# A change to a kernel

A Trainium2 kernel in raw Bass. Each change is traced through the code before it is run; then its result is given, and at the end why.

## The inputs

From the reference program:

~~~python
kernel_name = 'mk_seq_postln_d1_jaxref_r8_02c4b4'
_drawn_inputs = setup_inputs
def setup_inputs(seed: int=0):
    np.random.seed(seed)
    _w = jnp.asarray
    def _L0_attn_setup():
        import jax, jax.numpy as jnp
        import numpy as np
        DIM = 128
        HEADS = 16
        DIM_HEAD = DIM // HEADS
        LATENT = DIM // 4
        SCALE = DIM_HEAD ** (-0.5)
        key = jax.random.key(seed)
        ks = jax.random.split(key, 8)
        B, S = (2, 256)
        init = lambda k, shape, fan_in: jax.random.normal(k, shape, jnp.float32) * fan_in ** (-0.5)
        return {'x': jax.random.normal(ks[0], (B, S, DIM), jnp.float32), 'Wq': init(ks[1], (DIM, DIM), DIM), 'bq': jnp.zeros((DIM,), jnp.float32), 'Wl': init(ks[2], (DIM, LATENT), DIM), 'bl': jnp.zeros((LATENT,), jnp.float32), 'Wk': init(ks[3], (LATENT, DIM), LATENT), 'bk': jnp.zeros((DIM,), jnp.float32), 'Wv': init(ks[4], (LATENT, DIM), LATENT), 'bv': jnp.zeros((DIM,), jnp.float32), 'Wo': init(ks[5], (DIM, DIM), DIM), 'bo': jnp.zeros((DIM,), jnp.float32)}
    _L0_attn_in = _L0_attn_setup()
    def _L0_ffn_setup():
        import jax, jax.numpy as jnp
        import numpy as np
        B, L, H, E, FF, C = (4, 256, 128, 8, 512, 2)
        key = jax.random.key(seed)
        ks = jax.random.split(key, 6)
        s = 0.02
        return {'x': jax.random.normal(ks[0], (B, L, H), dtype=jnp.float32), 'Wg': jax.random.normal(ks[1], (H, E), dtype=jnp.float32) * s, 'W1': jax.random.normal(ks[2], (E, H, FF), dtype=jnp.float32) * s, 'b1': jnp.zeros((E, FF), dtype=jnp.float32), 'W2': jax.random.normal(ks[3], (E, FF, H), dtype=jnp.float32) * s, 'b2': jnp.zeros((E, H), dtype=jnp.float32)}
    _L0_ffn_in = _L0_ffn_setup()
    _d = {'L0_attn_x': _L0_attn_in['x'], 'L0_attn_Wq': _L0_attn_in['Wq'], 'L0_attn_bq': _L0_attn_in['bq'], 'L0_attn_Wl': _L0_attn_in['Wl'], 'L0_attn_bl': _L0_attn_in['bl'], 'L0_attn_Wk': _L0_attn_in['Wk'], 'L0_attn_bk': _L0_attn_in['bk'], 'L0_attn_Wv': _L0_attn_in['Wv'], 'L0_attn_bv': _L0_attn_in['bv'], 'L0_attn_Wo': _L0_attn_in['Wo'], 'L0_attn_bo': _L0_attn_in['bo'], 'L0_ffn_Wg': _L0_ffn_in['Wg'], 'L0_ffn_W1': _L0_ffn_in['W1'], 'L0_ffn_b1': _L0_ffn_in['b1'], 'L0_ffn_W2': _L0_ffn_in['W2'], 'L0_ffn_b2': _L0_ffn_in['b2']}
    _x0 = _d['L0_attn_x']
    _d['L0_attn_x'] = jax.random.normal(jax.random.fold_in(jax.random.key(seed), 1), (16, 256, 128), dtype=_x0.dtype)
    del _x0
    return _d
def setup_inputs(seed=0):
    import zlib
    import numpy as np
    out = dict(_drawn_inputs(seed))
    spreads = {'L0_attn_bq': (0.0, 0.436),
     'L0_attn_bl': (0.0, 0.1),
     'L0_attn_bk': (0.0, 0.8),
     'L0_attn_bv': (0.0, 0.1),
     'L0_attn_bo': (0.0, 0.1),
     'L0_ffn_b1': (0.0, 0.427),
     'L0_ffn_b2': (0.0, 0.1)}
    factors = {}
    for name, (base, spread) in spreads.items():
        noise = np.random.default_rng([zlib.crc32(name.encode()), seed]).standard_normal(out[name].shape)
        drawn = base * np.exp(spread * noise) if base else spread * noise
        out[name] = jnp.asarray(drawn.astype(out[name].dtype))
    for name, factor in factors.items():
        out[name] = (out[name] * factor).astype(out[name].dtype)
    return out
~~~

## The kernel

This version passes the check below. Parts that the changes do not touch are left out, as marked.

~~~python
from contextlib import ExitStack
import concourse.bass as bass
from concourse import mybir
P = 128
ALU = mybir.AluOpType
ACT = mybir.ActivationFunctionType
AX = mybir.AxisListType.X
F32 = mybir.dt.float32
F32R = mybir.dt.float32r
BF16 = mybir.dt.bfloat16
F16 = mybir.dt.float16
I32 = mybir.dt.int32
U32 = mybir.dt.uint32
BATCHES, SEQ, D = 16, 256, 128
HEADS, DH, LATENT = 16, 8, 32
EXPERTS, FF = 8, 512
TOKENS = BATCHES * SEQ
CAPACITY = TOKENS * 2 // EXPERTS
TILES = TOKENS // P
PAIRS = BATCHES // 2
NPART = TILES * EXPERTS
SCALE = DH ** -0.5
EPS = 1e-5
NR = NG = 4
TERMS = 3
GATED = D + EXPERTS
CHUNKS = CAPACITY // P
SEARCH_STEPS = 12
FBLK = FF // P
SPARSE = EXPERTS - 1
DENSE = SPARSE
WINDOW = 3
SEARCH_UNITS, PRODUCT_UNITS = 3, (8, 6)
GROUPS = [(0, 2), (2, SPARSE - 2)]
HOT_TILES = [16, 4]
HOT_PARTS = [TILES // tiles for tiles in HOT_TILES]
EARLY_TURN = (1, 6)
BLOCKS = [[(0, 2)], [(2, 4), (6, SPARSE - 6)]]
TURN_CHUNK = 3
ID_BASE = TOKENS // 2
ALL_HEADS = BATCHES * HEADS
LEAD = 14
AFTER_PV = LEAD + HEADS + 2
PREP_AT = {"xT": -6, "k": -4, "q": -1, "v": 25, "xg": 18}
MAX_AT = 5
TAIL_AT = {"norm": 3, "oT": 6, "y": 10}
STATS_AT, RAW_AT = 12, 2
SLOTS, LOAD_X_AT = 3, 4
N_PERMS = 4 * 2
PREP_STEPS = 2 * HEADS
def schedule():
    at = {}
    for p in range(1, PAIRS):
        for job, step in PREP_AT.items():
            at.setdefault(PREP_STEPS * (p - 1) + (step if p > 1 else max(step, 0)), []).append((job, p))
    for m in range(BATCHES * NG):
        at.setdefault(NR * m + MAX_AT, []).append(("max", m))
    for b in range(BATCHES):
        for job, step in TAIL_AT.items():
            at.setdefault(HEADS * b + AFTER_PV + step, []).append((job, b))
    return at
JOBS_AT = schedule()
PROLOGUE = [(job, 0) for job in PREP_AT]
NUMBER = {job: n for n, job in enumerate(PROLOGUE + [job for step in sorted(JOBS_AT) for job in JOBS_AT[step]])}
STEPS = AFTER_PV + HEADS * (BATCHES - 1) + STATS_AT + 1
class Count:
    def __init__(self):
        self.value = 0
    def next(self):
        self.value += 1
        return self.value
def head_of(r, gg):
    return 2 * NG * (r // 2) + 2 * gg + r % 2
def post_ln_layer(nc, x, Wq, bq, Wl, bl, Wk, bk, Wv, bv, Wo, bo, Wg, W1, b1, W2, b2, out):
    with ExitStack() as ctx:
        def sb(name, shape, dt=F32):
            return ctx.enter_context(nc.sbuf_tensor(name, shape, dt))
        def psum(name, shape):
            return ctx.enter_context(nc.psum_tensor(name, shape, F32))
        def sem(name):
            return ctx.enter_context(nc.semaphore(name))
        q_split = nc.dram_tensor("q_split", [2, NR, 1 + TERMS, DH, NG, 2, SEQ], F32, kind="Internal").ap()
        k_split = nc.dram_tensor("k_split", [2, NR, 1 + TERMS, DH, NG, 2, SEQ], F32, kind="Internal").ap()
        x1_table = nc.dram_tensor("x1_table", [TOKENS, GATED], F32, kind="Internal").ap()
        summed = nc.dram_tensor("summed", [TOKENS, D], F32, kind="Internal").ap()
# ... lines 86 to 114 left out
        k_hi, k_lo = sb("k_hi", [P, 2 * SEQ], F32R), sb("k_lo", [P, 2 * SEQ], F32R)
        q_hi, q_lo = sb("q_hi", [P, 2 * SEQ], F32R), sb("q_lo", [P, 2 * SEQ], F32R)
        v_stage = sb("v_stage", [P, 4, D])
        v_ones = sb("v_ones", [P, 2, 2, HEADS, 32])
        q_stack = sb("q_stack", [P, SLOTS, NR, NG, SEQ], F32R)
        k_stack = sb("k_stack", [P, 2, NG, 2, SEQ], F32R)
        row_max = sb("row_max", [P, NG, 2 * NR])
        shift_t = sb("shift_t", [2 * NR, NG, P], F32R)
        probs = sb("probs", [P, 8, 2 * SEQ])
        oT_raw = sb("oT_raw", [P, 2, SEQ])
        den = sb("den", [P, 2 * HEADS])
        o_nat, oT = sb("o_nat", [P, 2, D]), sb("oT", [P, SEQ])
        stats = sb("stats", [P, TILES, 6])
        mean2, gap, square = sb("mean2", [P, TILES]), sb("gap", [P, TILES]), sb("square", [P, TILES])
# ... lines 129 to 136 left out
        k_half_in = [sem(f"k_half_in{b}") for b in range(2)]
        zeros_set, blocks_out, padding_set = sem("zeros_set"), [sem(f"blocks_out{i}") for i in range(2)], sem("padding_set")
        x_in = [sem(f"x_in{p}") for p in range(PAIRS)]
        job_full, job_free = [sem(f"job_full{i}") for i in range(2)], [sem(f"job_free{i}") for i in range(2)]
# ... lines 141 to 143 left out
        wo_scaled, bo_summed, bo_ready = sem("wo_scaled"), sem("bo_summed"), sem("bo_ready")
        hi_done, k_hi_done, q_hi_done = sem("hi_done"), sem("k_hi_done"), sem("q_hi_done")
        k_cut, q_cut = sem("k_cut"), sem("q_cut")
        k_stored, q_stored = sem("k_stored"), sem("q_stored")
        k_first, q_first = ([sem(f"{name}_first{b}") for b in range(2)] for name in "kq")
        q_in, k_in = [sem(f"q_in{i}") for i in range(SLOTS)], [sem(f"k_in{i}") for i in range(2)]
        shift_in = [sem(f"shift_in{i}") for i in range(NG)]
        first_full, first_free = sem("first_full"), sem("first_free")
        second_full, exp_done = sem("second_full"), sem("exp_done")
# ... lines 153 to 183 left out
        def by_group(flat):
            return [flat[:, TILES * 32 * first:TILES * 32 * (first + n)].rearrange("p (t e s) -> p t e s", t=TILES, e=n)
                    for first, n in GROUPS]
        hot_a = by_group(probs[:].bitcast(F16).rearrange("p a b -> p (a b)"))
        hT = sb("hT", [P, 2, FBLK, 512])
        hot_b = by_group(hT[:].bitcast(F16).rearrange("p a b c -> p (a b c)"))
# ... lines 190 to 193 left out
        gates = sb("gates", [P, 2, CHUNKS])
        taken_t = (k_hi[:].bitcast(F32), q_hi[:].bitcast(F32))
        y_sum = kq_full[:].rearrange("p s (c d) -> p s c d", c=4)
        y_out = v_ones[:].rearrange("p s j h c -> p (s j h c)").rearrange("p (s k d) -> p s k d", s=2, k=CHUNKS)
        dense_w1, dense_w2 = v_stage[:].rearrange("p a b -> p (a b)"), xT[:].rearrange("p (c d) -> p c d", c=FBLK)
        dense_h, dense_x = probs[:, 0:FBLK], probs[:, FBLK]
        window_h = (k_lo[:].bitcast(F32), q_lo[:].bitcast(F32), oT_raw[:].rearrange("p s i -> p (s i)"), kq_full[:, 0])
        window_x = kq_full[:, 1]
        window_turn, window_up, window_down = banks[:, 4], (banks[:, 0], banks[:, 1], banks[:, 2], banks[:, 0]), banks[:, 1]
# ... lines 203 to 224 left out
        turned, turned_copied = sem("turned"), sem("turned_copied")
        up_full, gelu_done = sem("up_full"), sem("gelu_done")
        down_full, y_summed, y_made = sem("down_full"), sem("y_summed"), sem("y_made")
        scattered = [sem(f"scattered{e}") for e in range(EXPERTS)]
        f_in = [sem(f"f_in{i}") for i in range(4)]
        f_statted, f_averaged, f_rooted = sem("f_statted"), sem("f_averaged"), sem("f_rooted")
        f_inverted, f_biased, f_out = sem("f_inverted"), sem("f_biased"), sem("f_out")
        f_done, f_done_too = sem("f_done"), sem("f_done_too")
        SCATTERED = 16 * CHUNKS
        SPARSE_BLOCKS, DENSE_BLOCKS = 2 * SPARSE, TILES // 4 - WINDOW
        assert 2 * DENSE_BLOCKS <= SPARSE_BLOCKS
        block = ctx.enter_context(nc.Block())
        def product_of(first, n):
            at = {0: ps_second[:, 0, 0:64], 2: ps_second[:, 1, 0:128], 6: ps_second[:, 0, 64:128]}[first]
            return at[0:32 * n, 0:32 * n]
        def bank_of(job):
            return ps_job[:, NUMBER[job] % 2]
        def last_free(engine, job):
            if NUMBER[job] >= 2:
                engine.wait_ge(job_free[NUMBER[job] % 2], NUMBER[job] // 2)
        def made(engine, job):
            engine.wait_ge(job_full[NUMBER[job] % 2], NUMBER[job] // 2 + 1)
        def copied_out(engine, job):
            engine.wait_ge(job_free[NUMBER[job] % 2], NUMBER[job] // 2 + 1)
        x_tiled = x.rearrange("b (s p) d -> p (b s) d", p=P)
        summed_rows = summed.rearrange("(t p) d -> p t d", p=P)
        out_rows = out.rearrange("b (s p) d -> p (b s) d", p=P)
        N_WEIGHTS, N_LATE, N_EXPERTS, N_BLOCKS = 8, 3, 2, 3
        BY_DVE = 2
        QT = TILES // 4
        @block.sync
        def _(sp):
            sp.dma_start(rows[:, 0:4, 0:D], x_tiled[:, 0:4]).then_inc(x_in[0], 16)
            for dst, src in ((wl[:], Wl), (bl_col[0:LATENT], bl.unsqueeze(1)), (wk_nat[:], Wk),
                             (wv[LATENT:LATENT + 1], bv.unsqueeze(0))):
                sp.dma_start(dst, src).then_inc(weights_in, 16)
            def write_blocks(ring):
                block_of = lambda split, first, last: split[ring, :, 0, first:last].rearrange("r d g s i -> r (d g s i)")
                sp.dma_start(block_of(q_split, 0, DH), probs[0:NR * 2 * DH, 0:2]).then_inc(blocks_out[ring], 16)
                sp.dma_start(block_of(k_split, 1, DH), probs[0:NR * 2 * (DH - 1), 0:2]).then_inc(blocks_out[ring], 16)
                sp.dma_start(block_of(k_split, 0, 1), probs[0:NR * 2, 2:4]).then_inc(blocks_out[ring], 16)
            sp.wait_ge(zeros_set, 2)
            write_blocks(0)
            sp.dma_start(rows[:, 4:8, 0:D], x_tiled[:, 4:8]).then_inc(x_in[1], 16)
            late_loads = [(bo_all[:], bo.unsqueeze(0).to_broadcast([P, D])), (wo, Wo), (wg[:], Wg)]
            assert len(late_loads) == N_LATE
            for dst, src in late_loads:
                sp.dma_start(dst, src).then_inc(late_in, 16)
            for b in range(2):
                cols = slice(b * SEQ, (b + 1) * SEQ)
                for hi, lo_, hi_sem, cut_sem, first, dram, hi_terms in (
                        (k_hi, k_lo, k_hi_done, k_cut, k_first, k_split, (1, 3)),
                        (q_hi, q_lo, q_hi_done, q_cut, q_first, q_split, (1, 2))):
                    sp.wait_ge(hi_sem, 1)
                    for t in hi_terms:
                        sp.dma_start(dram[0, :, t, :, :, b].rearrange("r d g i -> r (d g) i"),
                                     hi[:, cols].bitcast(F32)).then_inc(first[b], 16)
                    sp.wait_ge(cut_sem, 1)
                    sp.dma_start(dram[0, :, 6 - sum(hi_terms), :, :, b].rearrange("r d g i -> r (d g) i"),
                                 lo_[:, cols].bitcast(F32)).then_inc(first[b], 16)
            def load_shift(m):
                b, r = divmod(m, NR)
                copied_out(sp, ("max", m))
                sp.dma_start(q_stack[32 * r:32 * r + 1, b % SLOTS, r].rearrange("p g i -> p (g i)").bitcast(F32),
                             shift_t[:, r].bitcast(F32)).then_inc(shift_in[r], 16)
            def load_w1(e, side):
                sp.dma_start(w1_buf[:, side], W1[e]).then_inc(w1_in[side], 16)
            def load_w2(e, side):
                sp.dma_start(w2_buf[:, side], W2[e].rearrange("(c f) h -> f c h", f=P)).then_inc(w2_in[side], 16)
            write_blocks(1)
            expert_loads = [(b2_all[:], b2.rearrange("e h -> (e h)").unsqueeze(0).to_broadcast([P, EXPERTS * D])),
                            (b1_rows[:], b1.rearrange("e (c f) -> (e c) f", f=P))]
            for m in range(BATCHES * NG):
                load_shift(m)
            for dst, src in expert_loads:
                sp.dma_start(dst, src).then_inc(experts_in, 16)
            for side in range(2):
                load_w1(side, side)
                load_w2(side, side)
            sp.wait_ge(v_ready, 2 * BATCHES)
            sp.dma_start(dense_w1, W1[DENSE]).then_inc(dense_w_in, 16)
            made(sp, ("v", PAIRS - 1))
            sp.dma_start(dense_w2, W2[DENSE].rearrange("(c f) h -> f c h", f=P)).then_inc(dense_w_in, 16)
            sp.wait_ge(rows_scaled, TILES)
            sp.dma_start(summed.rearrange("(t p) d -> p t d", p=P), rows[:, :, 0:D]).then_inc(sum_out, 16)
            sp.wait_ge(gates_made, 1)
            sp.dma_start(x1_table.rearrange("(t p) d -> p t d", p=P), rows[:]).then_inc(table_out, 16)
            for e in range(2, SPARSE):
                sp.wait_ge(up_full, 8 * (e - 1))
                load_w1(e, e % 2)
                sp.wait_ge(down_full, 2 * (e - 1))
                load_w2(e, e % 2)
            for e in range(SPARSE):
                sp.wait_ge(scattered[e], SCATTERED)
            for q in range(4):
                sp.dma_start(acc[:, q * QT:(q + 1) * QT], summed_rows[:, q * QT:(q + 1) * QT]).then_inc(f_in[q], 16)
            for q in range(4):
                sp.wait_ge(f_done, (QT - BY_DVE) * (q + 1))
                sp.wait_ge(f_done_too, BY_DVE * (q + 1))
                sp.dma_start(out_rows[:, q * QT:(q + 1) * QT], xc_all[:, q * QT:(q + 1) * QT]).then_inc(f_out, 16)
            sp.wait_ge(f_out, 64)
        @block.gpsimd
        def _(pool):
# ... lines 328 to 333 left out
            g.memset(eps_col[:], EPS).then_inc(consts_set, 1)
            g.memset(probs[:, 0:2], 0.0).then_inc(zeros_set, 1)
            g.memset(probs[0:4 * NR, 2:4], 1.0).then_inc(zeros_set, 1)
            g.memset(v_ones[:], 0.0).then_inc(hi_done, 1)
            pool.wait_ge(hi_done, 2)
            for i in range(2):
                at = i * (DH + 1) + DH
                ins = g.memset(v_ones[:, :, :, i::2, at:at + 1], 1.0)
            ins.then_inc(consts_set, 1)
            def split(p):
                for job, full, hi, lo_, hi_sem, cut_sem, stored, dram, hi_terms in (
                        ("k", k_full, k_hi, k_lo, k_hi_done, k_cut, k_stored, k_split, (1, 3)),
                        ("q", q_full, q_hi, q_lo, q_hi_done, q_cut, q_stored, q_split, (1, 2))):
                    copied_out(pool, (job, p))
                    if p == 1:
                        for b in range(2):
                            pool.wait_ge((k_first if job == "k" else q_first)[b], 16 * TERMS)
                    elif p:
                        pool.wait_ge(stored, 16 * TERMS * (p - 1))
                    g.tensor_copy(hi[:], full).then_inc(hi_sem, 1)
                    pool.wait_ge(hi_sem, p + 1)
                    g.tensor_tensor(lo_[:], full, hi[:].bitcast(F32), ALU.subtract).then_inc(cut_sem, 1)
                    if p == 0:
                        continue
# ... lines 358 to 362 left out
                    if p >= 2 and job == "q":
                        for b in (2 * p - 4, 2 * p - 3):
                            pool.wait_ge(q_in[b % SLOTS], 16 * NR * (b // SLOTS + 1))
                    for t in hi_terms:
                        g.dma_start(dram[p % 2, :, t].rearrange("r d g s i -> r (d g s i)"),
                                    hi[:].bitcast(F32)).then_inc(stored, 16)
                    pool.wait_ge(cut_sem, p + 1)
                    g.dma_start(dram[p % 2, :, 6 - sum(hi_terms)].rearrange("r d g s i -> r (d g s i)"),
                                lo_[:].bitcast(F32)).then_inc(stored, 16)
            def load_k(p):
                if p >= 2:
                    pool.wait_ge(second_full, 2 * HEADS * (p - 1))
                if p == 1:
                    pool.wait_ge(blocks_out[1], 16 * N_BLOCKS)
                pool.wait_ge(k_stored, 16 * TERMS * p)
                g.dma_start(k_stack[:, p % 2].rearrange("p g s i -> p (g s i)").bitcast(F32),
                            k_split[p % 2].rearrange("r t d g s i -> (r t d) (g s i)")).then_inc(k_in[p % 2], 16)
            def load_q(b):
                if b == 2:
# ... lines 382 to 384 left out
                if b < 2:
                    pool.wait_ge(q_first[b], 16 * TERMS)
                else:
                    pool.wait_ge(q_stored, 16 * TERMS * (b // 2))
                for r in range(NR):
                    g.dma_start(q_stack[32 * r:32 * r + 32, b % SLOTS, r].bitcast(F32),
                                q_split[b // 2 % 2, r, :, :, :, b % 2].rearrange("t d g i -> (t d) g i")
                                ).then_inc(q_in[b % SLOTS], 16)
            def copy_v(b):
                side = b % 2
                if b >= 2:
                    pool.wait_ge(pv_done, NG * (b - 1))
                src = v_stage[:, 2 * side:2 * side + 2].rearrange("p j (h d) -> p j h d", h=HEADS)
                for i in range(2):
                    at = i * (DH + 1)
                    g.tensor_copy(v_ones[:, side, :, i::2, at:at + DH], src[:, :, i::2]).then_inc(v_ready, 1)
            def add_bias(p):
                these = rows[:, 4 * p:4 * p + 4, 0:D]
                g.tensor_tensor(these, these, bo_all[:].unsqueeze(1).to_broadcast([P, 4, D]),
                                ALU.add).then_inc(rows_biased, 1)
# ... lines 405 to 411 left out
            g.affine_select(out=upper_b[:], in_=ones_b[:], compare_op=ALU.is_gt, fill=0.0, base=0,
                            pattern=[[1, P]], channel_multiplier=-1).then_inc(indices_set, 1)
            split(0)
            pool.wait_ge(blocks_out[0], 16 * N_BLOCKS)
            for b in range(2):
                pool.wait_ge(k_first[b], 16 * TERMS)
                g.dma_start(k_stack[:, 0, :, b].bitcast(F32),
                            k_split[0, :, :, :, :, b].rearrange("r t d g i -> (r t d) g i")).then_inc(k_half_in[b], 16)
                pool.wait_ge(padding_set, b + 1)
                load_q(b)
# ... lines 422 to 427 left out
            for p in range(1, PAIRS):
                made(pool, ("xT", p))
                add_bias(p)
                split(p)
                if p > 1:
                    copied_out(pool, ("v", p - 1))
# ... lines 434 to 442 left out
            for part in range(HOT_PARTS[0]):
                ts = slice(part * HOT_TILES[0], (part + 1) * HOT_TILES[0])
                pool.wait_ge(hot_b_made, part + 1)
                ids = token_id[:, ts].unsqueeze(2).unsqueeze(3).to_broadcast([P, HOT_TILES[0], GROUPS[0][1], 32])
                g.tensor_tensor(hot_b[0][:, ts], hot_b[0][:, ts], ids, ALU.mult).then_inc(hot_id_made[0], 1)
            every, halves = range(CHUNKS), (range(CHUNKS // 2), range(CHUNKS // 2, CHUNKS))
            def gather(e, chunks=every):
                side = e % 2
                if e >= 2:
                    pool.wait_ge(turned, 2 * (e - 1))
                    pool.wait_ge(gates_kept, e - 1)
                for c in chunks:
                    g.indirect_dma_start(taken[:, side, c], None, x1_table,
                                         bass.IndirectOffsetOnAxis(ap=index[:, e, c:c + 1], axis=0)
                                         ).then_inc(taken_in[2 * side + c // 4], 16)
            def scatter(e, chunks=every):
                if e:
                    pool.wait_ge(scattered[e - 1], SCATTERED)
                for c in chunks:
                    pool.wait_ge(y_made, CHUNKS * e + c + 1)
                    g.indirect_dma_start(summed, bass.IndirectOffsetOnAxis(ap=index[:, e, c:c + 1], axis=0),
                                         y_out[:, e % 2, c], None, compute_op=ALU.add).then_inc(scattered[e], 16)
# ... lines 465 to 481 left out
            for q in range(1, 4):
                pool.wait_ge(f_in[q], 16)
                these = slice(QT * q, QT * (q + 1))
                g.tensor_tensor(xc_all[:, these], xc_all[:, these], acc[:, these], ALU.add).then_inc(acc_added, 1)
        @block.scalar
        def _(act):
            s = nc.scalar
            for dst, src in ((wq_nat[:], Wq), (bias_rows[:, 0], bq.unsqueeze(0)), (bias_rows[:, 1], bk.unsqueeze(0)),
                             (wv[0:LATENT], Wv)):
                act.dma_start(dst, src).then_inc(weights_in, 16)
            def evacuate(job, n):
                if job not in ("xT", "k", "q", "v", "oT"):
                    return
                made(act, (job, n))
                bank = bank_of((job, n))
                if job == "xT":
                    ins = s.copy(xT[:], bank)
                elif job in ("k", "q"):
                    full, col, cut_sem = (k_full, bk_col, k_cut) if job == "k" else (q_full, bq_col, q_cut)
                    if n:
                        act.wait_ge(cut_sem, n)
                    ins = s.activation(full, bank, ACT.Identity, bias=col[:, 0:1])
                elif job == "v":
                    if n:
                        act.wait_ge(v_ready, 4 * n)
                    ins = s.copy(v_stage[:].rearrange("p a b -> p (a b)"), bank)
                else:
                    ins = s.copy(oT[:], bank[:, 0:SEQ])
                ins.then_inc(job_free[NUMBER[(job, n)] % 2], 1)
            act.wait_ge(consts_set, 3)
            s.activation(warm[:], eps_col[:, 0:1], ACT.Exp).then_inc(warmed, 1)
            evacuate("xT", 0)
            act.wait_ge(weights_in, 16 * N_WEIGHTS)
            act.wait_ge(bias_out, 2)
            for job, n in PROLOGUE[1:]:
                evacuate(job, n)
            for step in range(STEPS):
                p, k = divmod(step - LOAD_X_AT, PREP_STEPS)
                if k == 0 and 2 <= p + 2 < PAIRS:
                    act.dma_start(rows[:, 4 * p + 8:4 * p + 12, 0:D], x_tiled[:, 4 * p + 8:4 * p + 12]).then_inc(x_in[p + 2], 16)
                for job, n in JOBS_AT.get(step, []):
                    evacuate(job, n)
                head = step - LEAD
                b, k = divmod(head - RAW_AT - 2, HEADS)
                if k == 0 and 1 <= b <= BATCHES:
                    act.wait_ge(pv_done, NG * b)
                    if b >= 2:
                        made(act, ("norm", b - 2))
                    s.copy(oT_raw[:].rearrange("p s i -> p (s i)"), ps_pv[:].rearrange("p s i -> p (s i)")
                           ).then_inc(o_copied, 1)
                if not 0 <= head < ALL_HEADS:
                    continue
                m, r = divmod(head, NR)
                act.wait_ge(second_full, head + 1)
                if r == 0 and m >= 2:
                    act.wait_ge(pv_done, m - 1)
                s.activation(probs[:, NR * (m % 2) + r], ps_second[:, head % 2], ACT.Exp, scale=SCALE).then_inc(exp_done, 1)
            act.wait_ge(var_made, 1)
            s.activation(rstd[:], var_all[:], ACT.Sqrt, bias=eps_col[:, 0:1], scale=1.0 / D).then_inc(var_rooted, 1)
            act.wait_ge(lg_made, 1)
            s.activation(rows[:, :, D:GATED], lg[:], ACT.Sigmoid).then_inc(gates_made, 1)
            act.wait_ge(means_made, 1)
            def scale_rows(first, n):
                for t in range(first, min(first + n, TILES)):
                    s.activation(rows[:, t, 0:D], xc_all[:, t], ACT.Identity, scale=rstd[:, t:t + 1],
                                 bias=neg_mean[:, t:t + 1]).then_inc(rows_scaled, 1)
            scale_rows(0, 4)
            act.wait_ge(k_stored, 16 * TERMS * (PAIRS - 1))
            act.wait_ge(q_stored, 16 * TERMS * (PAIRS - 1))
            act.wait_ge(b1_out, 1)
            for i in range(WINDOW):
                act.wait_ge(window_turned, i + 1)
                s.copy(window_x, window_turn).then_inc(window_copied, 1)
                scale_rows(4 + 14 * i, 2)
                for f in range(FBLK):
                    act.wait_ge(window_up_full, FBLK * i + f + 1)
                    col = FBLK * DENSE + f
                    s.activation(window_h[f], window_up[f], ACT.Gelu, bias=b1_cols[:, col:col + 1]).then_inc(window_gelu, 1)
                    scale_rows(6 + 14 * i + 3 * f, 3)
                act.wait_ge(window_down_full, i + 1)
                s.copy(xc_all[:, 4 * i:4 * i + 4].rearrange("p c d -> p (c d)"), window_down).then_inc(window_kept, 1)
            assert 4 + 14 * WINDOW >= TILES
            for part in range(HOT_PARTS[1]):
                act.wait_ge(hot_b_made, HOT_PARTS[0] + part + 1)
                for t in range(part * HOT_TILES[1], (part + 1) * HOT_TILES[1]):
                    flat = hot_b[1][:, t].rearrange("p e s -> p (e s)")
                    ins = s.activation(flat, flat, ACT.Copy, scale=token_id[:, t:t + 1])
                ins.then_inc(hot_id_made[1], 1)
            def gelu(blk, fs):
                for f in fs:
                    act.wait_ge(up_full, FBLK * blk + f + 1)
                    if f == 0 and blk >= 2:
                        act.wait_ge(down_full, blk - 1)
                    col = FBLK * (blk // 2) + f
                    s.activation(hT[:, blk % 2, f], ps_up[:, f], ACT.Gelu, bias=b1_cols[:, col:col + 1]).then_inc(gelu_done, 1)
            def dense(i):
                act.wait_ge(dense_turned, i + 1)
                s.copy(dense_x, dense_bank).then_inc(dense_copied, 1)
                for f in range(FBLK):
                    act.wait_ge(dense_up, FBLK * i + f + 1)
                    if f == 0 and i:
                        act.wait_ge(dense_down, i)
                    col = FBLK * DENSE + f
                    s.activation(dense_h[:, f], dense_bank, ACT.Gelu, bias=b1_cols[:, col:col + 1]).then_inc(dense_gelu, 1)
# ... lines 586 to 592 left out
            def normalise(q):
                act.wait_ge(f_biased, q + 1)
                for t in range(QT * q, QT * (q + 1) - BY_DVE):
                    s.activation(xc_all[:, t], xc_all[:, t], ACT.Identity, scale=f_rstd[:, t:t + 1],
                                 bias=f_bias[:, t:t + 1]).then_inc(f_done, 1)
            for q in range(4):
                act.wait_ge(f_averaged, QT * (q + 1))
                s.activation(f_sd[:, q * QT:(q + 1) * QT].unsqueeze(2), f_mv[:, q * QT:(q + 1) * QT, 1:2], ACT.Sqrt,
                             bias=eps_col[:, 0:1]).then_inc(f_rooted, 1)
# ... lines 602 to 605 left out
        def _(pe):
            t_ = nc.tensor
            pe.wait_ge(consts_set, 2)
            def run_job(job, n):
# ... lines 610 to 624 left out
                elif job == "max":
                    pe.wait_ge(first_free, NR * (n + 1))
                    mm = t_.transpose(bank[0:2 * NR, 0:P], row_max[:, n % NG], ident[:])
                elif job == "norm":
                    pe.wait_ge(o_copied, n + 1)
# ... lines 630 to 647 left out
            def first_pass(u):
                b, head = divmod(u, HEADS)
                r, gg = divmod(head, NG)
                ring, side = b // 2 % 2, b % 2
                if head == 0:
                    if b < 2:
                        pe.wait_ge(k_half_in[b], 16)
                    elif side == 0:
                        pe.wait_ge(k_in[ring], 16 * ((b + 2) // 4))
                    pe.wait_ge(q_in[b % SLOTS], 16 * NR * (b // SLOTS + 1))
                if u >= 3:
                    pe.wait_ge(first_free, u - 2)
                for i in range(2):
                    mm = t_.matmul(ps_first[:, u % 3, i * SEQ:(i + 1) * SEQ], q_stack[:, b % SLOTS, r, gg, i * P:(i + 1) * P],
                                   k_stack[:, ring, gg, side], start=True, stop=True)
                mm.then_inc(first_full, 1)
            def second_pass(u):
                b, head = divmod(u, HEADS)
                r, gg = divmod(head, NG)
                ring, side = b // 2 % 2, b % 2
                if gg == 0:
                    pe.wait_ge(shift_in[r], 16 * (b + 1))
# ... lines 670 to 673 left out
                for j in range(2):
                    mm = t_.matmul(ps_second[:, u % 2, j * SEQ:(j + 1) * SEQ], k_stack[:, ring, gg, side, j * P:(j + 1) * P],
                                   q_stack[:, b % SLOTS, r, gg], start=True, stop=True)
                mm.then_inc(second_full, 1)
# ... lines 678 to 743 left out
            def window_turn_rows(i):
                pe.wait_ge(rows_scaled, 4 * i + 4)
                if i:
                    pe.wait_ge(window_copied, i)
                for c in range(4):
                    mm = t_.transpose(window_turn[:, c * P:(c + 1) * P], rows[:, 4 * i + c, 0:D], ident[:])
                mm.then_inc(window_turned, 1)
# ... lines 751 to 764 left out
            def window_second(i, c, side):
                if c == 0 and side == 0:
                    pe.wait_ge(window_gelu, FBLK * i + FBLK)
                for f in (2 * side, 2 * side + 1):
                    mm = t_.matmul(window_down[:, c * P:(c + 1) * P], window_h[f][:, c * P:(c + 1) * P], dense_w2[:, f],
                                   start=(f == 0), stop=(f == FBLK - 1))
                if c == 3 and side:
                    mm.then_inc(window_down_full, 1)
            FIRST_UNITS, UNITS = 2 * FBLK, 4 * FBLK + 1
            def window_unit(u):
                if u >= UNITS * WINDOW - 1:
                    return
                i, k = divmod(u, UNITS)
                if k < FIRST_UNITS:
                    window_first(i, k // 2, k % 2)
                elif k == FIRST_UNITS and i + 1 < WINDOW:
                    window_turn_rows(i + 1)
                else:
                    k -= FIRST_UNITS + (i + 1 < WINDOW)
                    window_second(i, k // 2, k % 2)
            unit = Count()
            def window_units(n):
                for _ in range(n):
                    window_unit(unit.next() - 1)
# ... lines 789 to 816 left out
            def turn(blk):
                e, hb = divmod(blk, 2)
                pe.wait_ge(taken_in[2 * (e % 2) + hb], 64 * (e // 2 + 1))
                if blk:
                    pe.wait_ge(turned_copied, blk)
                for c in range(4):
                    mm = t_.transpose(ps_turn[:, c * P:(c + 1) * P], taken[:, e % 2, 4 * hb + c, 0:D], ident[:])
                mm.then_inc(turned, 1)
# ... lines 825 to 852 left out
            def up(blk, fs):
                e, hb = divmod(blk, 2)
                if fs[0] == 0:
                    if hb == 0:
                        pe.wait_ge(w1_in[e % 2], 16 * (e // 2 + 1))
                    pe.wait_ge(turned_copied, blk + 1)
                for f in fs:
                    if blk:
                        pe.wait_ge(gelu_done, FBLK * blk + f - 3)
                    t_.matmul(ps_up[:, f], w1_buf[:, e % 2, f * P:(f + 1) * P], taken_t[blk % 2], start=True,
                              stop=True).then_inc(up_full, 1)
# ... lines 864 to 882 left out
            def dense_turn(i):
                if i == 0:
                    pe.wait_ge(rows_scaled, TILES)
                else:
                    pe.wait_ge(dense_added, i)
                for c in range(4):
                    mm = t_.transpose(dense_bank[:, c * P:(c + 1) * P], rows[:, 4 * (WINDOW + i) + c, 0:D], ident[:])
                mm.then_inc(dense_turned, 1)
            def dense_first(i, f):
                if f == 0:
                    pe.wait_ge(dense_copied, i + 1)
                else:
                    pe.wait_ge(dense_gelu, FBLK * i + f)
                t_.matmul(dense_bank, dense_w1[:, f * P:(f + 1) * P], dense_x, start=True, stop=True).then_inc(dense_up, 1)
            def dense_second(i, c):
                if c == 0:
                    pe.wait_ge(dense_gelu, FBLK * i + FBLK)
                for f in range(FBLK):
                    mm = t_.matmul(dense_bank[:, c * P:(c + 1) * P], dense_h[:, f, c * P:(c + 1) * P], dense_w2[:, f],
                                   start=(f == 0), stop=(f == FBLK - 1))
                if c == 3:
                    mm.then_inc(dense_down, 1)
# ... lines 905 to 916 left out
        def _(dve):
# ... lines 918 to 940 left out
            def take_maxima(u):
                m, r = divmod(u, NR)
                dve.wait_ge(first_full, u + 1)
                if r == 0 and m >= NG:
                    made(dve, ("max", m - NG))
                v.tensor_reduce(row_max[:, m % NG, 2 * r:2 * r + 2], ps_first[:, u % 3].rearrange("p (i j) -> p i j", i=2),
                                AX, ALU.max).then_inc(first_free, 1)
            def evacuate(job, n):
                if job not in ("max", "norm", "y", "xg"):
                    return
                made(dve, (job, n))
                bank = bank_of((job, n))
                if job == "max":
                    if n >= NG:
                        dve.wait_ge(shift_in[n % NG], 16 * (n // NG))
                    ins = v.tensor_scalar(shift_t[:, n % NG], bank[0:2 * NR, 0:P], -1.0, None, ALU.mult)
                elif job == "norm":
                    raw = bank.rearrange("p (x c) -> p x c", c=32)[:, :, 0:2 * (DH + 1)].rearrange("p x (h c) -> p x h c", h=2)
                    dens = den[:].rearrange("p (x h) -> p x h", h=2)
                    v.reciprocal(dens.unsqueeze(3), raw[:, :, :, DH:DH + 1]).then_inc(den_done, 1)
                    dve.wait_ge(den_done, n + 1)
                    if n:
                        made(dve, ("oT", n - 1))
                    ins = v.tensor_tensor(o_nat[:].rearrange("p i (y h d) -> p (i y) h d", h=2, d=DH), raw[:, :, :, 0:DH],
                                          dens.unsqueeze(3).to_broadcast([P, 2 * DH, 2, DH]), ALU.mult)
                elif job == "y":
                    dve.wait_ge(rows_biased, n // 2 + 1)
                    copied_out(dve, ("xg", n // 2))
                    both = bank[:, 0:2 * GATED].rearrange("p (i d) -> p i d", i=2)
                    v.tensor_tensor(xc_all[:, 2 * n:2 * n + 2], both[:, :, 0:D], rows[:, 2 * n:2 * n + 2, 0:D], ALU.add)
                    ins = v.tensor_tensor(logits[:, 2 * n:2 * n + 2], both[:, :, D:GATED], logits[:, 2 * n:2 * n + 2], ALU.add)
                else:
                    ins = v.tensor_tensor(logits[:, 4 * n:4 * n + 4], bank[:, 0:4 * EXPERTS].rearrange("p (c e) -> p c e", c=4),
                                          bo_g[:].unsqueeze(1).to_broadcast([P, 4, EXPERTS]), ALU.add)
                ins.then_inc(job_free[NUMBER[(job, n)] % 2], 1)
            def take_stats(b):
                copied_out(dve, ("y", b))
                for i in range(2):
                    v.bn_stats(stats[:, 2 * b + i], xc_all[:, 2 * b + i]).then_inc(stats_done, 1)
# ... lines 980 to 1122 left out
            def one_hot(group, part):
                ts = slice(part * HOT_TILES[group], (part + 1) * HOT_TILES[group])
                shape = [P, HOT_TILES[group] * GROUPS[group][1], 32]
                for hot, bits, done in ((hot_b, slot_b, hot_b_made), (hot_a, slot_a, hot_a_made)):
                    v.tensor_tensor(hot[group][:, ts].rearrange("p t e s -> p (t e) s"),
                                    iota32[:].unsqueeze(1).to_broadcast(shape),
                                    bits[group][:, ts].rearrange("p t e -> p (t e)").unsqueeze(2).to_broadcast(shape),
                                    ALU.is_equal).then_inc(done, 1)
            def pick(group):
                dve.wait_ge(tensor_step, read.next())
                for first, n in BLOCKS[group]:
                    for e in range(n):
                        rows_e = slice(32 * e, 32 * e + 32)
                        ins = v.tensor_copy(picked[rows_e, first // 3], product_of(first, n)[rows_e, rows_e])
                ins.then_inc(vector_step, 1)
                dve.wait_ge(vector_step, sent.next())
            def number(group):
                first, n = GROUPS[group]
                dve.wait_ge(tensor_step, read.next())
                v.tensor_scalar(index[:, first:first + n].rearrange("p e c -> p (e c)"),
                                ps_a[:, CHUNKS * first:CHUNKS * (first + n)], float(ID_BASE), None,
                                ALU.add).then_inc(found, 1)
            def copy_turned(blk):
                e, hb = divmod(blk, 2)
                dve.wait_ge(turned, blk + 1)
                v.tensor_copy(taken_t[blk % 2], ps_turn).then_inc(turned_copied, 1)
                if hb:
                    if e >= 2:
                        dve.wait_ge(y_made, CHUNKS * (e - 1))
                    v.tensor_copy(gates[:, e % 2].unsqueeze(2), taken[:, e % 2, :, D + e:D + e + 1]).then_inc(gates_kept, 1)
# ... lines 1153 to 1167 left out
            def scales(q):
                part = slice(QT * q, QT * (q + 1))
                dve.wait_ge(f_rooted, q + 1)
                v.reciprocal(f_rstd[:, part], f_sd[:, part]).then_inc(f_inverted, 1)
                dve.wait_ge(f_inverted, q + 1)
                v.scalar_tensor_tensor(out=f_bias[:, part].unsqueeze(2), in0=f_mv[:, part, 0:1], scalar=-1.0,
                                       in1=f_rstd[:, part].unsqueeze(2), op0=ALU.mult, op1=ALU.mult).then_inc(f_biased, 1)
                for t in range(QT * (q + 1) - BY_DVE, QT * (q + 1)):
                    v.tensor_scalar(xc_all[:, t], xc_all[:, t], f_mv[:, t, 0:1], f_rstd[:, t:t + 1], ALU.subtract,
                                    ALU.mult).then_inc(f_done_too, 1)
# ... lines 1178 to 1190 left out
            def take_dense(i):
                first = 4 * (WINDOW + i)
                these = xc_all[:, first:first + 4]
                dve.wait_ge(dense_down, i + 1)
                if i == 0:
                    dve.wait_ge(rows_scaled, TILES)
                v.tensor_tensor(these, dense_bank.rearrange("p (c d) -> p c d", c=4),
                                b2_all[:, DENSE:DENSE + 1].to_broadcast([P, 4, D]), ALU.add).then_inc(dense_added, 1)
                dve.wait_ge(dense_added, i + 1)
                v.tensor_tensor(these, these, dense_gate[:, first:first + 4].unsqueeze(2).to_broadcast([P, 4, D]),
                                ALU.mult).then_inc(dense_gated, 1)
            def gate_window(i):
                these = xc_all[:, 4 * i:4 * i + 4]
                dve.wait_ge(window_kept, i + 1)
                v.tensor_tensor(these, these, b2_all[:, DENSE:DENSE + 1].to_broadcast([P, 4, D]),
                                ALU.add).then_inc(window_biased, 1)
                dve.wait_ge(window_biased, i + 1)
                v.tensor_tensor(these, these, dense_gate[:, 4 * i:4 * i + 4].unsqueeze(2).to_broadcast([P, 4, D]),
                                ALU.mult).then_inc(dense_gated, 1)
# ... lines 1210 to 1237 left out
_INS = ['L0_attn_x', 'L0_attn_Wq', 'L0_attn_bq', 'L0_attn_Wl', 'L0_attn_bl', 'L0_attn_Wk', 'L0_attn_bk',
        'L0_attn_Wv', 'L0_attn_bv', 'L0_attn_Wo', 'L0_attn_bo', 'L0_ffn_Wg', 'L0_ffn_W1', 'L0_ffn_b1',
        'L0_ffn_W2', 'L0_ffn_b2']
def kernel(**inputs):
# ... lines 1242 to 1247 left out
    for name in _INS:
        a = _np.ascontiguousarray(inputs[name])
        arrays[f"in_{name}"] = a
        args.append(nc.dram_tensor(f"in_{name}", a.shape, _mybir.dt.from_np(a.dtype), kind="ExternalInput").ap())
    out = nc.dram_tensor("out", (BATCHES, SEQ, D), F32, kind="ExternalOutput").ap()
# ... lines 1253 to 1255 left out
~~~

## The check

Each version is built for the chip and then run in the instruction-level simulator with its race detector on. The run must end, and the outputs must be finite and agree with the reference within bounds. A version can fail by a data race, a semaphore race, a deadlock, NaN or inf, wrong values, a read of memory that it has not written, or a refusal by the build. The simulator fills memory that was never written with NaN and refuses most reads of bytes that still belong to an earlier tile.

## Change 1, to the kernel above

~~~diff
--- before.py
+++ after.py
@@ -252,36 +252,37 @@
         N_WEIGHTS, N_LATE, N_EXPERTS, N_BLOCKS = 8, 3, 2, 3
         BY_DVE = 2
         QT = TILES // 4
+        def store_first(engine, b):
+            cols = slice(b * SEQ, (b + 1) * SEQ)
+            for hi, lo_, hi_sem, cut_sem, first, dram, hi_terms in (
+                    (k_hi, k_lo, k_hi_done, k_cut, k_first, k_split, (1, 3)),
+                    (q_hi, q_lo, q_hi_done, q_cut, q_first, q_split, (1, 2))):
+                engine.wait_ge(hi_sem, 1)
+                for t in hi_terms:
+                    engine.dma_start(dram[0, :, t, :, :, b].rearrange("r d g i -> r (d g) i"),
+                                 hi[:, cols].bitcast(F32)).then_inc(first[b], 16)
+                engine.wait_ge(cut_sem, 1)
+                engine.dma_start(dram[0, :, 6 - sum(hi_terms), :, :, b].rearrange("r d g i -> r (d g) i"),
+                             lo_[:, cols].bitcast(F32)).then_inc(first[b], 16)
+        def write_blocks(engine, ring):
+            block_of = lambda split, first, last: split[ring, :, 0, first:last].rearrange("r d g s i -> r (d g s i)")
+            engine.dma_start(block_of(q_split, 0, DH), probs[0:NR * 2 * DH, 0:2]).then_inc(blocks_out[ring], 16)
+            engine.dma_start(block_of(k_split, 1, DH), probs[0:NR * 2 * (DH - 1), 0:2]).then_inc(blocks_out[ring], 16)
+            engine.dma_start(block_of(k_split, 0, 1), probs[0:NR * 2, 2:4]).then_inc(blocks_out[ring], 16)
         @block.sync
         def _(sp):
             sp.dma_start(rows[:, 0:4, 0:D], x_tiled[:, 0:4]).then_inc(x_in[0], 16)
             for dst, src in ((wl[:], Wl), (bl_col[0:LATENT], bl.unsqueeze(1)), (wk_nat[:], Wk),
                              (wv[LATENT:LATENT + 1], bv.unsqueeze(0))):
                 sp.dma_start(dst, src).then_inc(weights_in, 16)
-            def write_blocks(ring):
-                block_of = lambda split, first, last: split[ring, :, 0, first:last].rearrange("r d g s i -> r (d g s i)")
-                sp.dma_start(block_of(q_split, 0, DH), probs[0:NR * 2 * DH, 0:2]).then_inc(blocks_out[ring], 16)
-                sp.dma_start(block_of(k_split, 1, DH), probs[0:NR * 2 * (DH - 1), 0:2]).then_inc(blocks_out[ring], 16)
-                sp.dma_start(block_of(k_split, 0, 1), probs[0:NR * 2, 2:4]).then_inc(blocks_out[ring], 16)
             sp.wait_ge(zeros_set, 2)
-            write_blocks(0)
+            write_blocks(sp, 0)
             sp.dma_start(rows[:, 4:8, 0:D], x_tiled[:, 4:8]).then_inc(x_in[1], 16)
             late_loads = [(bo_all[:], bo.unsqueeze(0).to_broadcast([P, D])), (wo, Wo), (wg[:], Wg)]
             assert len(late_loads) == N_LATE
             for dst, src in late_loads:
                 sp.dma_start(dst, src).then_inc(late_in, 16)
-            for b in range(2):
-                cols = slice(b * SEQ, (b + 1) * SEQ)
-                for hi, lo_, hi_sem, cut_sem, first, dram, hi_terms in (
-                        (k_hi, k_lo, k_hi_done, k_cut, k_first, k_split, (1, 3)),
-                        (q_hi, q_lo, q_hi_done, q_cut, q_first, q_split, (1, 2))):
-                    sp.wait_ge(hi_sem, 1)
-                    for t in hi_terms:
-                        sp.dma_start(dram[0, :, t, :, :, b].rearrange("r d g i -> r (d g) i"),
-                                     hi[:, cols].bitcast(F32)).then_inc(first[b], 16)
-                    sp.wait_ge(cut_sem, 1)
-                    sp.dma_start(dram[0, :, 6 - sum(hi_terms), :, :, b].rearrange("r d g i -> r (d g) i"),
-                                 lo_[:, cols].bitcast(F32)).then_inc(first[b], 16)
+            store_first(sp, 0)
             def load_shift(m):
                 b, r = divmod(m, NR)
                 copied_out(sp, ("max", m))
@@ -291,7 +292,6 @@
                 sp.dma_start(w1_buf[:, side], W1[e]).then_inc(w1_in[side], 16)
             def load_w2(e, side):
                 sp.dma_start(w2_buf[:, side], W2[e].rearrange("(c f) h -> f c h", f=P)).then_inc(w2_in[side], 16)
-            write_blocks(1)
             expert_loads = [(b2_all[:], b2.rearrange("e h -> (e h)").unsqueeze(0).to_broadcast([P, EXPERTS * D])),
                             (b1_rows[:], b1.rearrange("e (c f) -> (e c) f", f=P))]
             for m in range(BATCHES * NG):
@@ -515,6 +515,8 @@
             act.wait_ge(bias_out, 2)
             for job, n in PROLOGUE[1:]:
                 evacuate(job, n)
+            store_first(act, 1)
+            write_blocks(act, 1)
             for step in range(STEPS):
                 p, k = divmod(step - LOAD_X_AT, PREP_STEPS)
                 if k == 0 and 2 <= p + 2 < PAIRS:
~~~

### Trace

1. Hunks in order.
   - Hunk 1 hoists `store_first(engine, b)` and `write_blocks(engine, ring)` above the engine blocks. On sync it keeps `write_blocks(sp, 0)` and `store_first(sp, 0)`. These touch `k_hi`, `k_lo`, `q_hi`, `q_lo`, `probs`, `k_split`, `q_split`, `k_first`, `q_first` and `blocks_out`.
   - Hunk 2 removes `write_blocks(1)` from sync, before the 64 `load_shift` calls.
   - Hunk 3 adds `store_first(act, 1)` and `write_blocks(act, 1)` on scalar, after the prologue evacuations and before step 0.

2. Hoisting and names. Both helpers use buffers, semaphores and constants made before `block`, and they execute when called. With `b=1`, `cols` is 256:512, and the destination is `dram[0, :, t, :, :, 1]`. These are the old bytes with the old shapes. For ring 1, `probs[0:64, 0:2]` gives 64 x 1024 floats for `q_split`. `probs[0:56, 0:2]` and `probs[0:8, 2:4]` serve `k_split`. Nothing is resized. The Trainium skill's DMA page lists plain copies from ACT as hardware-generated, like those from SP. No cast arises, because both sides are F32 after the bitcast. Operands are legal.

3. Semaphore totals. `k_first[0]` and `q_first[0]` each receive 3 x 16 = 48 from sync, and `k_first[1]` and `q_first[1]` each receive 48 from scalar. `blocks_out[0]` gets 48 from sync and `blocks_out[1]` gets 48 from scalar. Consumers wait for `16 * TERMS` = 48 and `16 * N_BLOCKS` = 48, always the full sum, so no partial mixture of two DMAs can meet a wait. No semaphore acquires a second issuing queue.

4. Are `k_hi` and `k_lo` written before scalar's DMAs read them? `engine.wait_ge(hi_sem, 1)` matches the pool copy in `split(0)`. `engine.wait_ge(cut_sem, 1)` matches its subtraction. The same pair serves q. The waits travelled with the helper, so both halves are covered.

5. Can pool overwrite those buffers while scalar's DMAs still read them? At `p == 1`, `split` waits for `k_first[0]` and `k_first[1]` at 48 before `g.tensor_copy(hi[:], full)`, and likewise for q. Later rounds are downstream of this one. The completion counts guard the reads whichever queue issued them.

6. Does scalar know that the zeros and ones in `probs` are set? Sync had `sp.wait_ge(zeros_set, 2)`; the moved call has no such wait. Pool's stream holds `g.memset(probs[:, 0:2], 0.0)`, then `g.memset(probs[0:4 * NR, 2:4], 1.0)`, and later `split(0)`, whose subtraction raises `k_cut` and then `q_cut`. Scalar waits for both in `store_first(act, 1)` immediately before `write_blocks(act, 1)`. The Trainium skill's GPSIMD page says each core starts instruction N+1 only after finishing its share of N, and an instruction completes when all eight cores are done. So `q_cut` at 1 implies both memsets finished on every core. The lost wait is replaced by a stronger one.

7. Deadlock around the new scalar waits. To leave `store_first(act, 1)`, scalar needs `q_cut` = 1, which needs pool to pass `copied_out(pool, ("k", 0))` and `("q", 0)`. Both evacuations are in `PROLOGUE[1:]`, already done by scalar. For `p=0` the `stored` and `k_first` waits are skipped. Pool then waits for `blocks_out[0]` and `k_first[0]` from sync, and for `k_first[1]` from scalar; scalar issues the last once `k_cut` is 1. Job ("k", 1) sits at step max(-4, 0) = 0, after the new calls, and pool needs it only in `split(1)`. No cycle appears in the printed lines. Parts of `split` and `load_q` are hidden and not guessed at.

8. Readers of ring 1 in DRAM. `load_k(1)` waits for `blocks_out[1]` at 48 and `k_stored` at 48 before reading all terms. `load_q(2)` has a `b == 2` branch whose lines are left out; the split's own term writes in ring 1 use terms 1 to 3, while `write_blocks` writes term 0, so writers are disjoint. `b=0,1` loads read ring 0, where `q_first[1]` and `k_first[1]` counts gate the b=1 half.

9. Does an Exp overwrite `probs` while scalar's block DMAs still read it? Head 0 comes at step 14: `s.activation(probs[:, NR * (m % 2) + r], ...)` writes slot 0, then 1, 2 and 3 for heads 1 to 3, exactly the sources of `write_blocks(act, 1)`. Heads 4 to 7 write slots 4 to 7, which the DMAs do not read; at head 8 slot 0 recurs. Program order on scalar only orders issue. Scalar itself waits only for `second_full >= head + 1` here, and `pv_done` only from m = 2. So protection must come through the tensor engine's `second_pass(0)`.

10. The printed part of `second_pass(0)` waits for `shift_in[0]` at 16. Before the change, that `load_shift(0)` DMA followed `write_blocks(1)` on sync's queue; now it is on another queue. Was the old safety that queue order? The Trainium skill's DMA page says nothing orders DMAs across the 16 engines, and a small DMA may use fewer engines than a 64-partition one. `shift_t[:, 0]` spans 8 partitions against a one-partition destination, so its completion could not cover all block reads. The old version therefore needed a real count on `blocks_out[1]` somewhere upstream of Exp 0. Such a count would hold for either issuer. The place left is among the hidden lines of `second_pass`, which partly left out cannot be quoted; this remains the open point.

11. Other scalar neighbours. The first x load, at step 4, writes `rows[:, 8:12]` and is disjoint from every moved operand. `evacuate("k", 1)` writes `k_full` after `k_cut` at 1, unaffected. On sync, `load_shift(0)` now follows `store_first(sp, 0)` and still waits for `copied_out(sp, ("max", 0))`, so `shift_t` is ready. The expert loads still follow all 64 shifts.

12. Weighing. Sources, completion counts, DRAM terms and the cycle check all hold. The lost `zeros_set` wait is covered by `q_cut`. The riskiest new access is the ring 1 block DMA reading `probs` ahead of Exp heads 0 to 3. No printed line closes it; the passing version needed a completion count for the same read, and that count would be indifferent to the issuing queue. If the protection was only sync's queue order, a data race would come first. The forecast is a pass, with that race as the residual risk.

Verdict before the run: it passes the check (chance of passing: 77 in 100).

### Result

The version failed with a data race.

~~~text
RaceCondition: Single-core race (core 0)
WRITE(probs) without proper synchronization with prior op READ(probs) that updates blocks_out1 to 16, but this WRITE only waited on blocks_out1 >= 0. The prior op is SDMA packets on HWDGE queue of Activation (qActDynamicHW) engines 0,1,2,3 (#10 on engine 0).
Prior Instruction I-1085 : ACT DMACopy out=[dt.float32@q_split_set+262144:[[65536, 4], [1024, 16], [1, 1024]]] in=[dt.float32@probs_set:[[4096, 64], [1, 1], [1, 1024]]] queue=qActDynamicHW mode=Copy oob_is_err=True cce_op=AluOpType.bypass single_packet=False ant_dge_precooked=False  update:S[blocks_out1]+=16
Current Instruction I-1098 : ACT Activation wait:S[second_full]>=1 out=[dt.float32@probs_set:[[4096, 128], [1, 512]]] in=[dt.float32@banks_set+2560:[[4096, 128], [1, 512]], 0, 0.3535533905932738, 0] func=ActivationFunctionType.Exp  update:S[exp_done]++1
~~~

## Trying a fix

The first block DMA of `write_blocks(act, 1)` (`q_split` offset 262144 is ring 1; 64 partitions of 1024 floats) reads `probs[0:64, 0:2]`. Its completion adds 16 to `blocks_out1`. Head 0's Exp writes slot 0 after waiting only for `second_full` at 1, so it counts nothing of that read. Scalar's program order covers issue, not completion. Before the change the DMA preceded `load_shift(0)` on sync's rings, where a later write follows an earlier read; `shift_in[0]` likely carried that to the Exp. Moving the call to scalar removed this, and step 10's count was not there. The repair must wait for all three DMAs, 48, before head 0. Heads 1 to 3 overwrite the other sources and inherit it. Waiting directly at head 0 leaves preceding scalar work free; ring 0 keeps its counts.

~~~diff
--- before.py
+++ after.py
@@ -535,4 +535,6 @@
                     continue
                 m, r = divmod(head, NR)
+                if head == 0:
+                    act.wait_ge(blocks_out[1], 16 * N_BLOCKS)
                 act.wait_ge(second_full, head + 1)
                 if r == 0 and m >= 2:
~~~

At 48 all three ring 1 block reads have completed, so Exp heads 0 to 3 may replace slots 0 to 3. The three DMAs are already issued on scalar and nothing else adds to `blocks_out[1]`, so the wait can neither deadlock nor meet an uncounted increment. The remaining risk is another reader or writer in left-out lines that leaned on sync's old order; the printed consumers all use full counts. A pass is likely. Chance of passing: 90 in 100.

The patched version passed the check.

The run confirms that a wait for 48 at head 0 satisfies the check and that no second fault was hidden behind the race. The patched version was not run on a chip. The patch cures the fault and keeps every moved line. Scalar gives up only the freedom to start head 0's Exp before the block stores complete. A wait for the same count just before the step loop would also do, but would hold scalar earlier.

## Why change 1 failed

The deciding rule comes from the DMA page of the Trainium skill: only the full completion count shows that a DMA is done, and completion is not FIFO per issuing engine. A chip could therefore store exponentials in place of zeros or ones; how often is not run. Before the change, a later shift load on sync's queue likely protected these reads. It covers a block read only on the engines that both use, and which ones it used is not printed.

The trace in hindsight. The forecast was wrong. Step 9 found the exact pair. Step 10 asked the right question, "Was the old safety that queue order?", then answered it wrongly: "The old version therefore needed a real count on `blocks_out[1]` somewhere upstream of Exp 0". It claimed that the completion of `load_shift(0)` "could not cover all block reads", and took this as proof that a count existed. The claim does not follow: a later DMA in the same queue fails to cover an earlier one only where the earlier one used engines that the later one does not, and partition counts alone do not show that. The pass proved only that the checker was satisfied, and the order on sync's queue could explain that, where the shift load ran on the engines that the block reads used.

The only printed wait on `blocks_out[1]` before the fix is in `load_k(1)` on pool. That load serves `k_in[1]`, which `first_pass` first needs at b = 2, so it does not stand upstream of head 0. Step 12 repeats the inferred count and turns a located race into a residual risk. The patched version passes once that count is really there. The counts of steps 2 and 3 (64, 56 and 8 partitions, 48 per semaphore) hold.

To carry over. When DMAs that read a buffer move to another engine's queue, find what still orders the buffer's next writer after them, such as a wait for their own full completion count, or for that of a later DMA in the new queue whose writes share every engine that they use. Do not infer a wait from the earlier version's pass, which may have rested on the old queue's order.
